# A change to a kernel

A Trainium2 kernel in Tile for eight cores. Each change is traced through the code before it is run; then its result is given, and at the end why.

## The inputs

From the reference program:

~~~python
kernel_name = 'mk_xattn_ffn_d1_seqx_r4_8b2873'
~~~

The reference program's inputs, by name, type and shape, before any split over the cores:

~~~text
x: bfloat16 [32, 128, 256]
ctx_768: bfloat16 [32, 128, 192]
L0_xattn_Wq: bfloat16 [256, 256]
L0_xattn_bq: bfloat16 [256]
L0_xattn_Wk: bfloat16 [192, 256]
L0_xattn_bk: bfloat16 [256]
L0_xattn_Wv: bfloat16 [192, 256]
L0_xattn_bv: bfloat16 [256]
L0_xattn_Wo: bfloat16 [256, 256]
L0_xattn_bo: bfloat16 [256]
L0_ffn_clip_x: bfloat16 [1]
L0_ffn_clip_down: bfloat16 [1]
L0_ffn_w_gate: bfloat16 [704, 256]
L0_ffn_w_up: bfloat16 [704, 256]
L0_ffn_w_down: bfloat16 [256, 704]
~~~

## The kernel

This version passes the check below.

~~~python
import numpy as np
from concourse.libnrt import get_dma_mask_from_physical, logical_to_physical_core_id
import concourse.tile as tile
from concourse import bass, mybir
F32 = mybir.dt.float32
BF16 = mybir.dt.bfloat16
I8 = mybir.dt.int8
AF = mybir.ActivationFunctionType
OP = mybir.AluOpType
AX = mybir.AxisListType
ET = mybir.EngineType
GROUPS = [list(range(8))]
B, T, C, CK, H, D, I = 4, 128, 256, 192, 16, 16, 704
NT = B * T
IR = I // 8
HR = C // 8
ITILES = [(t, 128) for t in range(5)] + [(5, 64)]
MAGIC = 12582912.0
EPS = 1e-5
def input_shard_spec():
    ax = ("core_a", "core_b", "hbm")
    return {
        "x": (ax, None, None),
        "ctx_768": (ax, None, None),
        "L0_ffn_w_gate": (ax, None),
        "L0_ffn_w_up": (ax, None),
        "L0_ffn_w_down": (ax, None),
    }
def kernel(tc, ins, outs):
    nc = tc.nc
    out = outs[0]
    from contextlib import ExitStack
    V, A, P, PE = nc.vector, nc.scalar, nc.gpsimd, nc.tensor
    with ExitStack() as es:
        cst = es.enter_context(tc.sbuf_pool(name="cst", bufs=1))
        sb = es.enter_context(tc.sbuf_pool(name="sb", bufs=1))
        wk = es.enter_context(tc.sbuf_pool(name="wk", bufs=3))
        es.enter_context(tc.manual_schedule(engines={ET.PE, ET.Activation, ET.DVE, ET.Pool, ET.SP}))
        xt = [cst.tile([128, 2, C], BF16, name=f"xt{h}") for h in range(2)]
        ct = [cst.tile([128, 2, CK], BF16, name=f"ct{h}") for h in range(2)]
        wq = cst.tile([128, 2, C], BF16, name="wq")
        bq = cst.tile([1, C], BF16, name="bq")
        wk_ = cst.tile([97, 2, C], BF16, name="wk_")
        wv_ = cst.tile([97, 2, C], BF16, name="wv_")
        wo = cst.tile([128, 2, C], BF16, name="wo")
        bo = cst.tile([128, C], BF16, name="bo")
        clips = cst.tile([1, 2], BF16, name="clips")
        wgu = cst.tile([IR, 2, C], BF16, name="wgu")
        wd = cst.tile([HR, I], BF16, name="wd")
        V.memset(bo[:], 0.0)
        A.dma_start(out=ct[0][:], in_=ins["ctx_768"][0:2].rearrange("b q c -> q b c"))
        nc.sync.dma_start(out=xt[0][:], in_=ins["x"][0:2].rearrange("b q c -> q b c"))
        A.dma_start(out=wk_[0:96, :, :], in_=ins["L0_xattn_Wk"].rearrange("(t p) n -> p t n", p=96))
        nc.sync.dma_start(out=wk_[96:97, 1, :], in_=ins["L0_xattn_bk"][None, :])
        nc.sync.dma_start(out=wq[:], in_=ins["L0_xattn_Wq"].rearrange("(t p) n -> p t n", p=128))
        nc.sync.dma_start(out=bq[:], in_=ins["L0_xattn_bq"][None, :])
        nc.sync.dma_start(out=wv_[0:96, :, :], in_=ins["L0_xattn_Wv"].rearrange("(t p) n -> p t n", p=96))
        nc.sync.dma_start(out=wv_[96:97, 1, :], in_=ins["L0_xattn_bv"][None, :])
        nc.sync.dma_start(out=ct[1][:], in_=ins["ctx_768"][2:4].rearrange("b q c -> q b c"))
        nc.sync.dma_start(out=xt[1][:], in_=ins["x"][2:4].rearrange("b q c -> q b c"))
        nc.sync.dma_start(out=wo[:], in_=ins["L0_xattn_Wo"].rearrange("(t p) n -> p t n", p=128))
        nc.sync.dma_start(out=bo[0:1, :], in_=ins["L0_xattn_bo"][None, :])
        A.preload_act_table_set("natural_log_exp_and_others")
        ident = cst.tile([128, 128], BF16, name="ident")
        identf = cst.tile([128, 128], F32, name="identf")
        mask = cst.tile([128, 2], F32, name="mask")
        warm = cst.tile([128, 512], BF16, name="warm")
        eps_t = cst.tile([128, 1], F32, name="eps_t")
        ones_b = cst.tile([1, 256], BF16, name="ones_b")
        ones_k = cst.tile([128, 128], BF16, name="ones_k")
        cT = sb.tile([97, 2, NT], BF16, name="cT")
        Va = sb.tile([128, B, H, D + 1], BF16, name="Va")
        P.memset(ident[:], 0.0)
        P.affine_select(ident[:], ident[:], [[-1, 128]], OP.not_equal, 1.0, 0, 1)
        V.memset(warm[:], 0.0)
        V.memset(cT[96:97, :, :], 1.0)
        V.memset(eps_t[:], EPS)
        V.memset(ones_b[:], 1.0)
        P.memset(ones_k[:], 1.0)
        V.tensor_reduce(
            mask[:], ident[:].rearrange("p (g a e) -> p a g e", g=4, a=2), AX.XY, OP.add
        )
        P.memset(Va[:, :, :, D : D + 1], 1.0)
        P.dma_start(out=wgu[:, 0, :], in_=ins["L0_ffn_w_gate"][:, :])
        P.dma_start(out=wgu[:, 1, :], in_=ins["L0_ffn_w_up"][:, :])
        P.dma_start(out=wd[:], in_=ins["L0_ffn_w_down"][:, :])
        P.dma_start(out=clips[:, 0:1], in_=ins["L0_ffn_clip_x"][None, :])
        P.dma_start(out=clips[:, 1:2], in_=ins["L0_ffn_clip_down"][None, :])
        P.tensor_copy(identf[:], ident[:])
        xn = sb.tile([128, B, C], BF16, name="xn")
        xnT = sb.tile([128, 2, NT], BF16, name="xnT")
        QT = sb.tile([128, 2, NT], BF16, name="QT")
        Km = sb.tile([128, 2, 2, NT], BF16, name="Km")
        st1 = sb.tile([128, B, 6], F32, name="st1")
        mv1 = sb.tile([128, B, 2], F32, name="mv1")
        rs1 = sb.tile([128, B], F32, name="rs1")
        qb = sb.tile([128, 2], F32, name="qb")
        kraw = sb.tile([128, 2, 2 * T], BF16, name="kraw")
        def rstd_of(rs, mv):
            A.activation(rs, mv, AF.Ln, bias=eps_t[:])
            A.activation(rs, rs, AF.Exp, scale=-0.5)
        x1 = sb.tile([128, B, C], F32, name="x1")
        xn2 = sb.tile([128, B, C], F32, name="xn2")
        amx = sb.tile([128, B + 1], F32, name="amx")
        wdq = sb.tile([HR, I], BF16, name="wdq")
        msg = sb.tile([128, 4, IR], BF16, name="msg")
        msgd = sb.tile([128, 6, HR], BF16, name="msgd")
        ev = sb.tile([128, 4, 8, IR], BF16, name="ev")
        evd = sb.tile([128, 8, 6, HR], BF16, name="evd")
        P.memset(msgd[:], 0.0)
        krow = cst.tile([1, 2, 128], F32, name="krow")
        xq = sb.tile([128, 2, NT], BF16, name="xq")
        xq8 = sb.tile([128, 2, NT], I8, name="xq8")
        xTs = sb.tile([128, 2, 2 * T], F32, name="xTs")
        hT = sb.tile([128, 6, NT], BF16, name="hT")
        amh = sb.tile([128, 2, 6], F32, name="amh")
        V.memset(amh[:], 0.0)
        V.memset(hT[64:128, 5, :], 0.0)
        psA = es.enter_context(tc.psum_pool(name="psA", bufs=1))
        if True:
            def ps(shape, dt, name, tag, bufs):
                return psA.tile(shape, dt, name=name, tag=tag, bufs=bufs)
            misc = lambda shape, dt, name: ps(shape, dt, name, "misc", 3)
            def warm_up(n, w, cols=512):
                for _ in range(n):
                    PE.matmul(w[:, 0:cols], lhsT=warm[:, 0:128], rhs=warm[:, 0:cols], start=True, stop=True)
            def ctx_T(h):
                p = misc([96, 2, 2 * T], BF16, "cps")
                for bb in range(2):
                    for kt in range(2):
                        PE.transpose(p[:, kt, bb * T : (bb + 1) * T], ct[h][:, bb, kt * 96 : (kt + 1) * 96], ident[:])
                A.copy(cT[0:96, :, h * 256 : (h + 1) * 256], p[:])
            def k_mm(h, p, t):
                hs = slice(h * 256, (h + 1) * 256)
                cs = slice(t * 128, (t + 1) * 128)
                PE.matmul(p, lhsT=wk_[0:96, 0, cs], rhs=cT[0:96, 0, hs], start=True, stop=False)
                PE.matmul(p, lhsT=wk_[:, 1, cs], rhs=cT[:, 1, hs], start=False, stop=True)
            def k_evac(h, p, t, par, act):
                o = Km[:, t, par, h * 256 : (h + 1) * 256]
                if act:
                    A.activation(o, p, AF.Copy, scale=mask[:, par : par + 1])
                else:
                    V.tensor_scalar(o, p, mask[:, par : par + 1], None, OP.mult)
            def v_mm(h):
                p = misc([128, 2, C], F32, "vps")
                for bb in range(2):
                    ts = slice((2 * h + bb) * T, (2 * h + bb + 1) * T)
                    PE.matmul(p[:, bb, :], lhsT=cT[0:96, 0, ts], rhs=wv_[0:96, 0, :], start=True, stop=False)
                    PE.matmul(p[:, bb, :], lhsT=cT[:, 1, ts], rhs=wv_[:, 1, :], start=False, stop=True)
                A.copy(Va[:, 2 * h : 2 * h + 2, :, 0:D], p[:].rearrange("p b (h d) -> p b h d", d=D))
            def ln1_stats(h, bb):
                V.bn_stats(st1[:, 2 * h + bb, :], xt[h][:, bb, :])
                V.bn_aggr(mv1[:, 2 * h + bb, :], st1[:, 2 * h + bb, :])
            def ln1_rstd(h):
                rstd_of(rs1[:, 2 * h : 2 * h + 2], mv1[:, 2 * h : 2 * h + 2, 1])
            def x_T(h, p, kt):
                for bb in range(2):
                    PE.transpose(p[:, bb * T : (bb + 1) * T], xn[:, 2 * h + bb, kt * 128 : (kt + 1) * 128], ident[:])
            def q_bias():
                p = ps([128, 2], F32, "qbp", "S", 3)
                for t in range(2):
                    PE.matmul(p[:, t : t + 1], lhsT=bq[:, t * 128 : (t + 1) * 128], rhs=ones_b[:, 0:1], start=True, stop=True)
                V.tensor_scalar(qb[:], p[:], 0.25, None, OP.mult)
            def q_mm(h, p, t):
                hs = slice(h * 256, (h + 1) * 256)
                cs = slice(t * 128, (t + 1) * 128)
                for kt in range(2):
                    PE.matmul(p, lhsT=wq[:, kt, cs], rhs=xnT[:, kt, hs], start=kt == 0, stop=kt == 1)
            U = {}
            def rows(u):
                b, r = divmod(u, 4)
                return slice(b * T, (b + 1) * T), slice(32 * r, 32 * r + 32)
            def scores(us, ut):
                mms = [[], []]
                for u in us:
                    U[u] = {"S": ps([128, 4, T], F32, "S", "S", 3)}
                for u in ut:
                    U[u]["ST"] = ps([128, 4, T], F32, "ST", "ST", 2)
                for t in range(2):
                    for u in us:
                        ts, rs_ = rows(u)
                        mms[t].append((U[u]["S"][:, 2 * t : 2 * t + 2, :], QT[rs_, t, ts], Km[rs_, t, :, ts], dict(start=True, stop=True)))
                    for j in (2 * t, 2 * t + 1):
                        for u in ut:
                            ts, rs_ = rows(u)
                            mms[t].append((
                                U[u]["ST"][:, j, :], Km[rs_, j // 2, j % 2, ts], QT[rs_, j // 2, ts],
                                dict(start=j == 0, stop=False, skip_group_check=True),
                            ))
                for o, l, r_, kw in mms[0] + mms[1]:
                    PE.matmul(o, lhsT=l, rhs=r_, **kw)
            def S_max(u):
                m = wk.tile([128, 4], BF16, name="m", bufs=4)
                V.tensor_reduce(m[:], U[u]["S"][:], AX.X, OP.max, negate=True)
                U[u]["m"] = m
            def m_mm(u):
                ST, m = U[u]["ST"], U[u]["m"]
                for j in range(4):
                    PE.matmul(
                        ST[:, j, :], lhsT=m[:, j : j + 1].to_broadcast([128, 128]), rhs=ident[:],
                        start=False, stop=True, skip_group_check=True,
                    )
            def exp(u):
                PT = wk.tile([128, 4, T], BF16, name="PT", bufs=4)
                A.activation(PT[:], U[u]["ST"][:], AF.Exp)
                U[u]["PT"] = PT
            O, X = {}, {}
            def PV(u):
                b, r = divmod(u, 4)
                if r == 0:
                    O[b] = misc([128, H, D + 1], F32, "O")
                for j in range(4):
                    h = 8 * (j // 2) + 2 * r + (j % 2)
                    PE.matmul(O[b][:, h, :], lhsT=U[u]["PT"][:, j, :], rhs=Va[:, b, h, :], start=True, stop=True)
            def c1_rec(b):
                rec = wk.tile([128, H, 1], F32, name="rec")
                V.reciprocal(rec[:], O[b][:, :, D : D + 1])
                X.setdefault(b, {})["rec"] = rec
            def c1_mul(b):
                On = wk.tile([128, H, D], BF16, name="On")
                V.tensor_tensor(On[:], O[b][:, :, 0:D], X[b]["rec"][:].to_broadcast([128, H, D]), OP.mult)
                X[b]["On"] = On
            def c2(b):
                p = misc([128, 2, T], BF16, "oT_ps")
                oT = wk.tile([128, 2, T], BF16, name="oT")
                On = X[b]["On"][:].rearrange("p h d -> p (h d)")
                for t in range(2):
                    PE.transpose(p[:, t, :], On[:, t * 128 : (t + 1) * 128], ident[:])
                A.copy(oT[:], p[:])
                X[b]["oT"] = oT
            def c3a(b):
                xp = misc([128, C], F32, "xp")
                PE.matmul(xp[:], lhsT=ident[:], rhs=xt[b // 2][:, b % 2, :], start=True, stop=False)
                PE.matmul(xp[:], lhsT=ones_k[:], rhs=bo[:], start=False, stop=False)
                X.setdefault(b, {})["xp"] = xp
            def c3b(b):
                for t in range(2):
                    PE.matmul(X[b]["xp"][:], lhsT=X[b]["oT"][:, t, :], rhs=wo[:, t, :], start=False, stop=t == 1)
            def c4_stats(b):
                X[b]["st"] = wk.tile([128, 6], F32, name="st2")
                V.bn_stats(X[b]["st"][:], X[b]["xp"][:])
            def c4_aggr(b):
                X[b]["mv"] = wk.tile([128, 2], F32, name="mv2")
                V.bn_aggr(X[b]["mv"][:], X[b]["st"][:])
            def c4_copy(b):
                A.copy(x1[:, b, :], X[b]["xp"][:])
            def c4_rstd(b):
                rs2 = wk.tile([128, 1], F32, name="rs2")
                rstd_of(rs2[:], X[b]["mv"][:, 1:2])
                X[b]["rs"] = rs2
            def c4_nb(b):
                nb2 = wk.tile([128, 1], F32, name="nb2")
                V.tensor_scalar(nb2[:], X[b]["mv"][:, 0:1], -1.0, X[b]["rs"][:], OP.mult, OP.mult)
                X[b]["nb"] = nb2
            def c4_xn2(b):
                P.tensor_scalar(xn2[:, b, :], x1[:, b, :], X[b]["rs"][:], X[b]["nb"][:], OP.mult, OP.add)
            def c4_max(b):
                V.tensor_reduce(amx[:, b : b + 1], xn2[:, b, :], AX.X, OP.max, apply_absolute_value=True)
            W = {}
            am = wk.tile([IR, 3], F32, name="am_w", bufs=1)
            sc = wk.tile([IR, 3], F32, name="sc_w", bufs=1)
            inv = wk.tile([IR, 3], F32, name="inv_w", bufs=1)
            V.memset(am[:], 1.0)
            def w_absmax_gu():
                V.tensor_reduce(am[:, 0:2], wgu[:], AX.X, OP.max, apply_absolute_value=True)
            def w_absmax_d():
                V.tensor_reduce(am[0:HR, 2:3], wd[:], AX.X, OP.max, apply_absolute_value=True)
            def w_scale():
                V.tensor_scalar(sc[:], am[:], 1.0 / 127.0, None, OP.mult)
            def w_inv():
                V.reciprocal(inv[:], sc[:])
            gq = sb.tile([IR, 2, C], BF16, name="gq")
            def w_quant():
                for g in range(2):
                    tmp = wk.tile([IR, C], F32, name="tmp_gu", bufs=2)
                    P.tensor_scalar(tmp[:], wgu[:, g, :], inv[:, g : g + 1], MAGIC, OP.mult, OP.add)
                    P.tensor_scalar(gq[:, g, :], tmp[:], -MAGIC, sc[:, g : g + 1], OP.add, OP.mult)
                tmp = wk.tile([HR, I], F32, name="tmp_d", bufs=1)
                P.tensor_scalar(tmp[:], wd[:], inv[0:HR, 2:3], MAGIC, OP.mult, OP.add)
                P.tensor_scalar(wdq[:], tmp[:], -MAGIC, sc[0:HR, 2:3], OP.add, OP.mult)
            def w_T():
                p = misc([128, 4, IR], BF16, "wps")
                for g in range(2):
                    for kt in range(2):
                        PE.transpose(p[:, 2 * g + kt, :], gq[:, g, kt * 128 : (kt + 1) * 128], ident[0:IR, 0:IR])
                A.copy(msg[:], p[:])
            def w_Td():
                p = misc([128, 6, HR], BF16, "wpd")
                for t, n in ITILES:
                    PE.transpose(p[0:n, t, :], wdq[:, t * 128 : t * 128 + n], ident[0:HR, 0:HR])
                A.copy(msgd[:, 0:5, :], p[:, 0:5, :])
                A.copy(msgd[0:64, 5, :], p[0:64, 5, :])
            def w_send():
                with tc.collective(replica_groups=GROUPS, shared_outs=[ev[:], evd[:]], sems=2) as cc:
                    r0, r1 = cc.sems
                    inc = cc.remote_dma_broadcast_einops(ev[:], msg[:], remote_sem=r0, repeat="R p g f -> S p g R f")
                    incd = cc.remote_dma_broadcast_einops(evd[:], msgd[:], remote_sem=r1, repeat="R p t f -> S p R t f")
                    cc.wait_inc(r0, inc, acquire=[ev[:]])
                    cc.wait_inc(r1, incd, acquire=[evd[:]])
            wps = ps([128, 512], F32, "warmp", "ST", 2)
            warm_up(6, wps)
            cp = [misc([96, 2 * T], BF16, "cps") for _ in range(2)]
            for kt in range(2):
                for bb in range(2):
                    PE.transpose(cp[kt][:, bb * T : (bb + 1) * T], ct[0][:, bb, kt * 96 : (kt + 1) * 96], ident[:])
            warm_up(1, wps)
            ln1_stats(0, 0)
            ln1_stats(0, 1)
            ln1_rstd(0)
            A.copy(cT[0:96, 0, 0:256], cp[0][:])
            V.tensor_copy(cT[0:96, 1, 0:256], cp[1][:])
            for bb in range(2):
                V.tensor_scalar(xn[:, bb, :], xt[0][:, bb, :], mv1[:, bb, 0:1], rs1[:, bb : bb + 1], OP.subtract, OP.mult)
            kp = [ps([128, 2 * T], F32, "kps", "S", 3) for _ in range(2)]
            k_mm(0, kp[0][:], 0)
            k_mm(0, kp[1][:], 1)
            for par in range(2):
                k_evac(0, kp[0][:], 0, par, True)
            xp_ = [misc([128, 2 * T], BF16, "xps") for _ in range(2)]
            x_T(0, xp_[0], 0)
            x_T(0, xp_[1], 1)
            V.tensor_copy(xnT[:, 0, 0:256], xp_[0][:])
            A.copy(xnT[:, 1, 0:256], xp_[1][:])
            qp = [misc([128, 2 * T], F32, "qps"), ps([128, 2 * T], F32, "qps2", "S", 3)]
            warm_up(1, wps)
            q_bias()
            for par in range(2):
                k_evac(0, kp[1][:], 1, par, False)
            for t in range(2):
                q_mm(0, qp[t][:], t)
            A.activation(QT[:, 0, 0:256], qp[0][:], AF.Identity, bias=qb[:, 0:1], scale=0.25)
            V.tensor_scalar(QT[:, 1, 0:256], qp[1][:], 0.25, qb[:, 1:2], OP.mult, OP.add)
            v_mm(0)
            def bn1(b):
                V.bn_stats(st1[:, b, :], xt[b // 2][:, b % 2, :])
            def ag1(b):
                V.bn_aggr(mv1[:, b, :], st1[:, b, :])
            def xn1(b):
                V.tensor_scalar(xn[:, b, :], xt[b // 2][:, b % 2, :], mv1[:, b, 0:1], rs1[:, b : b + 1], OP.subtract, OP.mult)
            kinv = cst.tile([1, 2], F32, name="kinv")
            def k0():
                A.activation(kinv[:], clips[:], AF.Exp, scale=-1.0)
            def k1():
                V.tensor_scalar(kinv[:], kinv[:], 127.0, 127.0, OP.mult, OP.add)
            def k2():
                V.reciprocal(kinv[:], kinv[:])
            def k3():
                V.tensor_copy(krow[:], kinv[:].unsqueeze(2).to_broadcast([1, 2, 128]))
            def run(tab, u):
                for f, *args in tab.get(u, []):
                    f(*args)
            def k_half1():
                p = misc([128, 2, 2 * T], F32, "kps1")
                for t in range(2):
                    k_mm(1, p[:, t, :], t)
                A.copy(kraw[:], p[:])
                for par in range(2):
                    P.tensor_scalar(Km[:, :, par, 256:512], kraw[:], mask[:, par : par + 1], None, OP.mult)
            def x_half1():
                p = misc([128, 2, 2 * T], BF16, "xps1")
                for kt in range(2):
                    x_T(1, p[:, kt, :], kt)
                A.copy(xnT[:, :, 256:512], p[:])
            def q_half1():
                p = misc([128, 2, 2 * T], F32, "qps1")
                for t in range(2):
                    q_mm(1, p[:, t, :], t)
                for t in range(2):
                    A.activation(QT[:, t, 256:512], p[:, t, :], AF.Identity, bias=qb[:, t : t + 1], scale=0.25)
            EARLY = {0: [(ctx_T, 1)]}
            LATE = {
                0: [(k_half1,), (bn1, 2), (bn1, 3), (ag1, 2), (ag1, 3), (ln1_rstd, 1)],
                1: [(xn1, 2), (xn1, 3), (x_half1,), (w_absmax_gu,)],
                2: [(q_half1,), (c1_rec, 0), (c1_mul, 0), (c2, 0), (c3a, 0), (w_scale,)],
                3: [(c3b, 0), (c4_copy, 0), (v_mm, 1), (w_absmax_d,), (w_scale,), (k0,), (w_inv,), (w_quant,)],
                4: [(c4_stats, 0), (c1_rec, 1), (c4_aggr, 0), (c1_mul, 1), (k1,), (c2, 1), (c3a, 1), (c4_rstd, 0)],
                5: [(c3b, 1), (c4_nb, 0), (c4_xn2, 0), (k2,), (c4_copy, 1), (w_T,), (k3,)],
                6: [(c1_rec, 2), (c4_stats, 1), (c1_mul, 2), (c4_aggr, 1), (c2, 2), (c3a, 2), (c4_rstd, 1), (w_Td,), (w_send,)],
                7: [(c3b, 2), (c4_nb, 1), (c4_xn2, 1), (c4_max, 0)],
            }
            scores((0, 1), (0, 1))
            for p in range(8):
                a_, b_ = 2 * p, 2 * p + 1
                S_max(a_)
                S_max(b_)
                if p:
                    PV(a_ - 2)
                    PV(a_ - 1)
                run(EARLY, p)
                scores((a_ + 2, b_ + 2) if p < 7 else (), (a_, b_) if p else ())
                m_mm(a_)
                exp(a_)
                m_mm(b_)
                exp(b_)
                run(LATE, p)
            PV(14)
            b = 3
            c3a(b)
            PV(15)
            xT = [ps([128, 2, 2 * T], F32, "xT", "ST", 2) for _ in range(2)]
            def xn2_T(b):
                for t in range(2):
                    PE.transpose(xT[b // 2][:, t, (b % 2) * T : (b % 2 + 1) * T], xn2[:, b, t * 128 : (t + 1) * 128], identf[:])
            def c4_xn2_act(b):
                A.activation(xn2[:, b, :], X[b]["xp"][:], AF.Identity, bias=X[b]["nb"][:], scale=X[b]["rs"][:])
            wps = ps([128, 512], F32, "warmp", "S", 3)
            c1_rec(b)
            c1_mul(b)
            c4_stats(2)
            c4_aggr(2)
            xn2_T(0)
            warm_up(2, wps)
            c2(b)
            c4_rstd(2)
            c4_copy(2)
            c4_nb(2)
            c4_xn2_act(2)
            warm_up(1, wps)
            c3b(b)
            warm_up(5, wps)
            xn2_T(1)
            c4_stats(b)
            c4_max(1)
            c4_aggr(b)
            mm = wk.tile([128, 2], F32, name="mm", bufs=1)
            c4_rstd(b)
            V.tensor_reduce(mm[:, 0:1], X[b]["xp"][:], AX.X, OP.max)
            V.tensor_reduce(mm[:, 1:2], X[b]["xp"][:], AX.X, OP.min)
            V.tensor_scalar(amx[:, 3:5], mm[:], X[b]["mv"][:, 0:1], X[b]["rs"][:], OP.subtract, OP.mult)
            c4_max(2)
            xn2_T(2)
            warm_up(5, wps)
            c4_nb(b)
        def max_send(am, nm, behind):
            mine = cst.tile([1, 1], F32, name="mine" + nm)
            every = cst.tile([1, 8], F32, name="every" + nm)
            a1 = cst.tile([128, 1], F32, name="a1" + nm)
            V.tensor_reduce(a1[:], am, AX.X, OP.max, apply_absolute_value=True)
            behind()
            p1 = ps([1, 128], F32, "p1", "S", 3)
            PE.transpose(p1[:], a1[:], identf[:])
            V.tensor_reduce(mine[:], p1[:], AX.X, OP.max)
            with tc.collective(replica_groups=GROUPS, shared_outs=[every[:]], sems=1) as cc:
                (recv,) = cc.sems
                inc = cc.remote_dma_broadcast_einops(every[:], mine[:], remote_sem=recv, repeat="R p f -> S p (R f)")
                cc.wait_inc(recv, inc, acquire=[every[:]])
            return every
        def max_scale(every, k, nm):
            p2 = ps([128, 8], F32, "p2", "S", 3)
            PE.matmul(p2[:], lhsT=k, rhs=every[:], start=True, stop=True)
            s = cst.tile([128, 1], F32, name="s" + nm)
            inv = cst.tile([128, 1], F32, name="inv" + nm)
            V.tensor_reduce(s[:], p2[:], AX.X, OP.max)
            V.reciprocal(inv[:], s[:])
            return s, inv
        def behind_x():
            c4_xn2_act(3)
            A.copy(xTs[:], xT[0][:])
            c4_copy(3)
            A.preload_act_table(AF.Silu)
        everyx = max_send(amx[:], "x", behind_x)
        xn2_T(3)
        warm_up(1, wps)
        sx, invx = max_scale(everyx, krow[:, 0, :], "x")
        warm_up(4, wps)
        V.tensor_scalar(xq8[:, :, 0:256], xTs[:], invx[:], None, OP.mult)
        V.tensor_copy(xq[:, :, 0:256], xq8[:, :, 0:256])
        A.activation(xq8[:, :, 256:512], xT[1][:], AF.Copy, scale=invx[:])
        A.copy(xq[:, :, 256:512], xq8[:, :, 256:512])
        hmin = wk.tile([128, NT], BF16, name="hmin", bufs=1)
        if True:
            def h_min(t, n):
                V.tensor_scalar(hmin[0:n, :], hT[0:n, t, :], 1.0, None, OP.mult, OP.min, accum_out=amh[0:n, 1, t : t + 1])
            for t, n in ITILES:
                G = ps([128, NT], F32, "G", *(("S", 3) if t < 3 else ("ST", 2) if t < 5 else ("S", 3)))
                Up = misc([128, NT], F32, "Up")
                isl = slice(t * 128, t * 128 + n)
                for g, Pt in ((0, G), (1, Up)):
                    for hs in (slice(0, 256), slice(256, 512)) if t == 0 else (slice(0, 512),):
                        for kt in range(2):
                            PE.matmul(
                                Pt[0:n, hs], lhsT=ev[:, 2 * g + kt, :, :].rearrange("p r f -> p (r f)")[:, isl],
                                rhs=xq[:, kt, hs], start=kt == 0, stop=kt == 1,
                            )
                sg = wk.tile([128, NT], F32, name="sg")
                A.activation(sg[0:n, :], G[0:n, :], AF.Silu, scale=sx[0:n, :])
                V.tensor_tensor_reduce(
                    hT[0:n, t, :], Up[0:n, :], sg[0:n, :], sx[0:n, :], -3.0e38, OP.mult, OP.max, accum_out=amh[0:n, 0, t : t + 1]
                )
                if t:
                    h_min(t - 1, 128)
            h_min(5, 64)
        ot = sb.tile([128, B, C], BF16, name="ot")
        every = sb.tile([128, 8, B, C], BF16, name="every")
        hq8 = sb.tile([128, 6, NT], I8, name="hq8")
        hq = sb.tile([128, 6, NT], BF16, name="hq")
        if True:
            wps = ps([128, 512], F32, "warmp", "S", 3)
            warm_up(7, wps)
            everyh = max_send(amh[:].rearrange("p a t -> p (a t)"), "h", lambda: None)
            warm_up(3, wps)
            sh, invh = max_scale(everyh, krow[:, 1, :], "h")
            warm_up(6, wps)
            yps = []
            for b in range(B):
                ts = slice(b * T, (b + 1) * T)
                V.tensor_scalar(hq8[:, :, ts], hT[:, :, ts], invh[:], None, OP.mult)
                A.copy(hq[:, 0:4, ts], hq8[:, 0:4, ts])
                P.tensor_copy(hq[:, 4:6, ts], hq8[:, 4:6, ts])
                yp = ps([128, C], F32, "yp", *(("misc", 3) if b < 3 else ("ST", 2)))
                for t, n in ITILES:
                    PE.matmul(yp[:], lhsT=hq[0:n, t, ts], rhs=evd[0:n, :, t, :], start=t == 0, stop=t == 5)
                yps.append(yp)
            for b in range(B):
                V.scalar_tensor_tensor(ot[:, b, :], yps[b][:], sh[:], x1[:, b, :], OP.mult, OP.add)
            out_b = out.rearrange("(r b) q c -> b q r c", b=B)
            with tc.collective(replica_groups=GROUPS, shared_outs=[every[:]], sems=B) as cc:
                for arm in tc.SwitchCoreId([ET.Pool, ET.SP, ET.Activation], n=128):
                    r = arm.logical % 8
                    phys = [logical_to_physical_core_id(arm.logical - r + k, arm.node_id_4) for k in range(8)]
                    masks = [get_dma_mask_from_physical(p, phys[0]) for p in phys]
                    if r == 0:
                        cc.wait_entry_barrier(synchronizes=[])
                    for b in range(B):
                        if r:
                            cc.remote_dma(
                                every[:, r, b, :], ot[:, b, :], remote_sem=cc.sems[b],
                                pid=phys[0] % 8, routing_id=arm.pa.rid, dma_engine_mask=masks[r],
                            )
                        else:
                            inc = sum(bin(m).count("1") for m in masks[1:])
                            cc.wait_inc(cc.sems[b], inc, acquire=[every[:, :, b, :]])
                            A.dma_start(out=out[b], in_=ot[:, b, :])
                            nc.sync.dma_start(out=out_b[b][:, 1:8, :], in_=every[:, 1:8, b, :])
~~~

## The check

Each version is built for the chip and then run in the instruction-level simulator with its race detector on. The run must end, and the outputs must be finite and agree with the reference within bounds. A version can fail by a data race, a semaphore race, a deadlock, NaN or inf, wrong values, a read of memory that it has not written, or a refusal by the build. The simulator fills memory that was never written with NaN and refuses most reads of bytes that still belong to an earlier tile. Tile gives a tile its slot at its first write; tiles of one tag take their slots in the order in which the code first writes them, while other ready work may be reordered; a deadlock over slots is found when the kernel is built.

## Change 1, to the kernel above

~~~diff
--- before.py
+++ after.py
@@ -50,6 +50,7 @@
         V.memset(bo[:], 0.0)
         A.dma_start(out=ct[0][:], in_=ins["ctx_768"][0:2].rearrange("b q c -> q b c"))
         nc.sync.dma_start(out=xt[0][:], in_=ins["x"][0:2].rearrange("b q c -> q b c"))
+        nc.sync.dma_start(out=xt[1][:], in_=ins["x"][2:4].rearrange("b q c -> q b c"))
         A.dma_start(out=wk_[0:96, :, :], in_=ins["L0_xattn_Wk"].rearrange("(t p) n -> p t n", p=96))
         nc.sync.dma_start(out=wk_[96:97, 1, :], in_=ins["L0_xattn_bk"][None, :])
         nc.sync.dma_start(out=wq[:], in_=ins["L0_xattn_Wq"].rearrange("(t p) n -> p t n", p=128))
@@ -57,7 +58,6 @@
         nc.sync.dma_start(out=wv_[0:96, :, :], in_=ins["L0_xattn_Wv"].rearrange("(t p) n -> p t n", p=96))
         nc.sync.dma_start(out=wv_[96:97, 1, :], in_=ins["L0_xattn_bv"][None, :])
         nc.sync.dma_start(out=ct[1][:], in_=ins["ctx_768"][2:4].rearrange("b q c -> q b c"))
-        nc.sync.dma_start(out=xt[1][:], in_=ins["x"][2:4].rearrange("b q c -> q b c"))
         nc.sync.dma_start(out=wo[:], in_=ins["L0_xattn_Wo"].rearrange("(t p) n -> p t n", p=128))
         nc.sync.dma_start(out=bo[0:1, :], in_=ins["L0_xattn_bo"][None, :])
         A.preload_act_table_set("natural_log_exp_and_others")
@@ -120,7 +120,7 @@
         if True:
             def ps(shape, dt, name, tag, bufs):
                 return psA.tile(shape, dt, name=name, tag=tag, bufs=bufs)
-            misc = lambda shape, dt, name: ps(shape, dt, name, "misc", 3)
+            misc = lambda shape, dt, name: ps(shape, dt, name, "misc", 2)
             def warm_up(n, w, cols=512):
                 for _ in range(n):
                     PE.matmul(w[:, 0:cols], lhsT=warm[:, 0:128], rhs=warm[:, 0:cols], start=True, stop=True)
@@ -208,7 +208,7 @@
             def PV(u):
                 b, r = divmod(u, 4)
                 if r == 0:
-                    O[b] = misc([128, H, D + 1], F32, "O")
+                    O[b] = ps([128, H, D + 1], F32, "O", "O", 1)
                 for j in range(4):
                     h = 8 * (j // 2) + 2 * r + (j % 2)
                     PE.matmul(O[b][:, h, :], lhsT=U[u]["PT"][:, j, :], rhs=Va[:, b, h, :], start=True, stop=True)
@@ -297,6 +297,12 @@
                     incd = cc.remote_dma_broadcast_einops(evd[:], msgd[:], remote_sem=r1, repeat="R p t f -> S p R t f")
                     cc.wait_inc(r0, inc, acquire=[ev[:]])
                     cc.wait_inc(r1, incd, acquire=[evd[:]])
+            def bn1(b):
+                V.bn_stats(st1[:, b, :], xt[b // 2][:, b % 2, :])
+            def ag1(b):
+                V.bn_aggr(mv1[:, b, :], st1[:, b, :])
+            def xn1(b):
+                V.tensor_scalar(xn[:, b, :], xt[b // 2][:, b % 2, :], mv1[:, b, 0:1], rs1[:, b : b + 1], OP.subtract, OP.mult)
             wps = ps([128, 512], F32, "warmp", "ST", 2)
             warm_up(6, wps)
             cp = [misc([96, 2 * T], BF16, "cps") for _ in range(2)]
@@ -307,36 +313,37 @@
             ln1_stats(0, 0)
             ln1_stats(0, 1)
             ln1_rstd(0)
+            bn1(2)
             A.copy(cT[0:96, 0, 0:256], cp[0][:])
             V.tensor_copy(cT[0:96, 1, 0:256], cp[1][:])
-            for bb in range(2):
-                V.tensor_scalar(xn[:, bb, :], xt[0][:, bb, :], mv1[:, bb, 0:1], rs1[:, bb : bb + 1], OP.subtract, OP.mult)
+            xn1(0)
+            xn1(1)
+            bn1(3)
             kp = [ps([128, 2 * T], F32, "kps", "S", 3) for _ in range(2)]
             k_mm(0, kp[0][:], 0)
-            k_mm(0, kp[1][:], 1)
-            for par in range(2):
-                k_evac(0, kp[0][:], 0, par, True)
             xp_ = [misc([128, 2 * T], BF16, "xps") for _ in range(2)]
             x_T(0, xp_[0], 0)
             x_T(0, xp_[1], 1)
+            k_mm(0, kp[1][:], 1)
+            warm_up(1, wps)
+            q_bias()
+            k_evac(0, kp[0][:], 0, 0, True)
             V.tensor_copy(xnT[:, 0, 0:256], xp_[0][:])
             A.copy(xnT[:, 1, 0:256], xp_[1][:])
-            qp = [misc([128, 2 * T], F32, "qps"), ps([128, 2 * T], F32, "qps2", "S", 3)]
-            warm_up(1, wps)
-            q_bias()
-            for par in range(2):
-                k_evac(0, kp[1][:], 1, par, False)
+            k_evac(0, kp[0][:], 0, 1, True)
+            k_evac(0, kp[1][:], 1, 0, False)
+            ag1(2)
+            ag1(3)
+            k_evac(0, kp[1][:], 1, 1, False)
+            qp = [misc([128, 2 * T], F32, "qps"), ps([128, 2 * T], F32, "qps2", "O", 1)]
             for t in range(2):
                 q_mm(0, qp[t][:], t)
             A.activation(QT[:, 0, 0:256], qp[0][:], AF.Identity, bias=qb[:, 0:1], scale=0.25)
             V.tensor_scalar(QT[:, 1, 0:256], qp[1][:], 0.25, qb[:, 1:2], OP.mult, OP.add)
+            ln1_rstd(1)
+            xn1(2)
+            xn1(3)
             v_mm(0)
-            def bn1(b):
-                V.bn_stats(st1[:, b, :], xt[b // 2][:, b % 2, :])
-            def ag1(b):
-                V.bn_aggr(mv1[:, b, :], st1[:, b, :])
-            def xn1(b):
-                V.tensor_scalar(xn[:, b, :], xt[b // 2][:, b % 2, :], mv1[:, b, 0:1], rs1[:, b : b + 1], OP.subtract, OP.mult)
             kinv = cst.tile([1, 2], F32, name="kinv")
             def k0():
                 A.activation(kinv[:], clips[:], AF.Exp, scale=-1.0)
@@ -367,15 +374,15 @@
                     q_mm(1, p[:, t, :], t)
                 for t in range(2):
                     A.activation(QT[:, t, 256:512], p[:, t, :], AF.Identity, bias=qb[:, t : t + 1], scale=0.25)
-            EARLY = {0: [(ctx_T, 1)]}
+            EARLY = {0: [(ctx_T, 1), (x_half1,)]}
             LATE = {
-                0: [(k_half1,), (bn1, 2), (bn1, 3), (ag1, 2), (ag1, 3), (ln1_rstd, 1)],
-                1: [(xn1, 2), (xn1, 3), (x_half1,), (w_absmax_gu,)],
-                2: [(q_half1,), (c1_rec, 0), (c1_mul, 0), (c2, 0), (c3a, 0), (w_scale,)],
-                3: [(c3b, 0), (c4_copy, 0), (v_mm, 1), (w_absmax_d,), (w_scale,), (k0,), (w_inv,), (w_quant,)],
-                4: [(c4_stats, 0), (c1_rec, 1), (c4_aggr, 0), (c1_mul, 1), (k1,), (c2, 1), (c3a, 1), (c4_rstd, 0)],
-                5: [(c3b, 1), (c4_nb, 0), (c4_xn2, 0), (k2,), (c4_copy, 1), (w_T,), (k3,)],
-                6: [(c1_rec, 2), (c4_stats, 1), (c1_mul, 2), (c4_aggr, 1), (c2, 2), (c3a, 2), (c4_rstd, 1), (w_Td,), (w_send,)],
+                0: [(k_half1,), (q_half1,), (w_absmax_gu,)],
+                1: [(w_absmax_d,), (w_scale,), (v_mm, 1), (k0,)],
+                2: [(c1_rec, 0), (w_inv,), (c1_mul, 0), (k1,), (c2, 0), (c3a, 0), (w_quant,)],
+                3: [(c3b, 0), (k2,)],
+                4: [(c1_rec, 1), (c4_stats, 0), (c1_mul, 1), (c4_copy, 0), (c4_aggr, 0), (c2, 1), (c3a, 1), (c4_rstd, 0), (k3,)],
+                5: [(c3b, 1), (c4_nb, 0), (c4_xn2, 0), (w_T,)],
+                6: [(c1_rec, 2), (c4_stats, 1), (c1_mul, 2), (c4_copy, 1), (c4_aggr, 1), (w_Td,), (w_send,), (c2, 2), (c3a, 2), (c4_rstd, 1)],
                 7: [(c3b, 2), (c4_nb, 1), (c4_xn2, 1), (c4_max, 0)],
             }
             scores((0, 1), (0, 1))
@@ -473,7 +480,7 @@
                 V.tensor_scalar(hmin[0:n, :], hT[0:n, t, :], 1.0, None, OP.mult, OP.min, accum_out=amh[0:n, 1, t : t + 1])
             for t, n in ITILES:
                 G = ps([128, NT], F32, "G", *(("S", 3) if t < 3 else ("ST", 2) if t < 5 else ("S", 3)))
-                Up = misc([128, NT], F32, "Up")
+                Up = ps([128, NT], F32, "Up", *(("misc", 2) if t % 3 < 2 else ("O", 1)))
                 isl = slice(t * 128, t * 128 + n)
                 for g, Pt in ((0, G), (1, Up)):
                     for hs in (slice(0, 256), slice(256, 512)) if t == 0 else (slice(0, 512),):
@@ -507,7 +514,7 @@
                 V.tensor_scalar(hq8[:, :, ts], hT[:, :, ts], invh[:], None, OP.mult)
                 A.copy(hq[:, 0:4, ts], hq8[:, 0:4, ts])
                 P.tensor_copy(hq[:, 4:6, ts], hq8[:, 4:6, ts])
-                yp = ps([128, C], F32, "yp", *(("misc", 3) if b < 3 else ("ST", 2)))
+                yp = ps([128, C], F32, "yp", *(("misc", 2) if b < 2 else ("O", 1) if b == 2 else ("ST", 2)))
                 for t, n in ITILES:
                     PE.matmul(yp[:], lhsT=hq[0:n, t, ts], rhs=evd[0:n, :, t, :], start=t == 0, stop=t == 5)
                 yps.append(yp)
~~~

### Trace

1. The hunks, in order.
 (a) The load of `xt[1]` moves up the SP queue, behind `xt[0]`.
 (b) The tag `misc` goes from 3 slots to 2.
 (c) `O[b]` leaves `misc` for a new tag `O` with 1 slot.
 (d) `bn1`, `ag1` and `xn1` are defined earlier.
 (e) The prologue is reordered: batch 2 and 3 statistics, `ln1_rstd(1)` and `xn1(2)`, `xn1(3)` come before the loop, `k_mm` for t=1 comes after the x transposes, and `qps2` moves from `S` to `O`.
 (f) `EARLY` and `LATE` are rearranged.
 (g) `Up` alternates over `misc`, `misc`, `O`.
 (h) `yp` uses `misc` for b<2, `O` for b=2, and `ST` for b=3.

2. PSUM space. Before: misc 3 + S 3 + ST 2 = 8 banks. After: misc 2 + S 3 + ST 2 + O 1 = 8. The Trainium skill gives 8 banks of 2 KiB per partition. The largest misc tiles, `kps1`, `qps1`, `vps` and `Up`, hold 2·256·4 = 2048 bytes, and `O` holds 16·17·4 = 1088. Each fits a bank, so space is not the concern.

3. Hunk (a): does any consumer run before the load is issued? `bn1(2)` reads `xt[1]` in the prologue, long after `nc.sync.dma_start(out=xt[1][:]...`. The tile and the source slice are unchanged, and only the queue position moves. Closed by that line.

4. Hunk (e), producers. `xn1(2)` reads `mv1[:, 2, 0:1]`, written by `ag1(2)`, which reads `st1[:, 2, :]` from `bn1(2)`. It also reads `rs1[:, 2:3]`, written by `ln1_rstd(1)` through `mv1[:, 2:4, 1]`, after both `ag1` calls. All are emitted in the order bn1, ag1, ln1_rstd, xn1. `rs1` columns 0:2 are written separately by `ln1_rstd(0)` before `xn1(0)`. No unwritten byte is read.

5. Hunk (e), slots. Every engine is in `manual_schedule`, so each keeps the code's order.
 misc: `cp[0]` and `cp[1]` fill both slots. The two `xps` tiles need the copies of `cp[0]` on A and `cp[1]` on V, both emitted earlier. `qps` takes the slot of `xp_[0]`, whose reader `V.tensor_copy(xnT[:, 0, 0:256], ...)` is earlier. `vps` takes the slot of `xp_[1]`, read by `A.copy(xnT[:, 1, 0:256], ...)`, also earlier.
 S: `kps`, `kps`, `qbp` occupy three slots; the first score tiles come after the read of `qbp` in `q_bias` and after all four `k_evac` calls.
 ST: `warmp` takes one slot, and its last warm-up precedes `scores((0, 1), (0, 1))`.
 `qps2` in `O` is read by the `QT[:, 1, 0:256]` evacuation before PV(0).
 Nothing here waits on something behind itself.

6. Hunk (c), tag `O` by hand. PV(0) to PV(3) run at p=1 and 2, and `c1_rec`/`c1_mul` for 0 are in LATE[2]. O[1] is first written by PV(4) at p=3. PV(7) is at p=4 and `c1_mul(1)` is in LATE[4]; O[2] starts with PV(8) at p=5. `c1_mul(2)` is in LATE[6], and O[3] starts with PV(12) at p=7. In each case the last reader is emitted before the next first write. `c1_mul(3)` precedes the `Up` of t=2. One slot suffices.

7. Hunk (f), misc in the first trips.
 p=0: `cps` replaces `qps` (read by the QT activation), and `xps1` replaces `vps` (read by the Va copy). LATE[0]: `kps1` replaces `cps`, and `qps1` replaces `xps1`.
 p=1: `vps` of half 1 replaces `kps1`, whose reader is `A.copy(kraw...)`.
 p=2: `oT_ps` of 0 replaces `qps1`, and `xp` of 0 replaces `vps`.
 Each replaced tile's last reader is already emitted.
 The data also holds: `x_half1` has `xn` 2 and 3 from step 4, and `q_half1` has `xnT[:, :, 256:512]`.

8. Hunk (f), weights and clips. Order: `w_absmax_gu` (0), `w_absmax_d`, `w_scale` (1), `w_inv`, `w_quant` (2), `w_T` (5), `w_Td`, `w_send` (6). `w_scale` now runs once, after both absmax calls, so `sc` is complete. `k0`, `k1`, `k2`, `k3` fall in trips 1, 2, 3, 4. `krow` is ready for `max_scale`. These orders hold.

9. Hunk (f), misc in trips 3 to 6, where `xp` lives across trips.
 p=4: `c4_stats(0)` and `c4_copy(0)` are emitted before `c2(1)` and `c3a(1)`, so `oT_ps` of 1 and `xp` of 1 find both slots free. The passing list had `c4_copy(1)` earlier too; here the copy was moved ahead of the allocation precisely for this.
 p=5: `xp` of 1 holds one slot, and `wps` takes the other after the copy of `oT` 1.
 p=6: `c4_stats(1)` and `c4_copy(1)` precede `wpd`; then `oT_ps` of 2 follows the msg copy and `xp` of 2 follows the msgd copies.
 Here too every release lies behind earlier instructions. After p=6, `xp` of 2 is live and `oT_ps` of 2 has been copied.

10. The tail, which the diff does not touch. Does batch 3 get the same care? After the loop come `PV(14)` and `c3a(3)`. `c3a(3)` first-writes `xp` of 3, which takes the slot of `oT_ps` 2. Now `misc` holds `xp` of 2 and `xp` of 3, both slots full.
 Then, in order: `c1_rec(b)`, `c1_mul(b)`, `c4_stats(2)`, `c4_aggr(2)`, `xn2_T(0)`, two warm-ups, `c2(b)`, `c4_rstd(2)`, `c4_copy(2)`, `c4_nb(2)`, `c4_xn2_act(2)`.
 `c2(3)` needs a third misc slot: `p = misc([128, 2, T], BF16, "oT_ps")`.

11. Can either slot come free before that write?
 `xp` of 3 is not released: `c3b(b)` still writes it, and `c3b` needs `X[3]["oT"]`, which comes from `c2(3)` itself.
 `xp` of 2 is still to be read by `A.copy(x1[:, b, :], X[b]["xp"][:])` in `c4_copy(2)` and by `A.activation(xn2[:, b, :], X[b]["xp"][:], ...)` in `c4_xn2_act(2)`. Both stand on A after `A.copy(oT[:], p[:])` of `c2(3)`. Activation is in the `manual_schedule`, which keeps the code's order, so they cannot pass that copy.
 The copy waits for the PE transposes into `p`, the transposes wait for a misc slot, and the slot waits for `c4_copy(2)` and `c4_xn2_act(2)` behind the copy. The circle is closed.

12. Was the same order harmless with three slots? Before, `O[3]`, `xp` of 2 and `xp` of 3 filled `misc`, and `oT_ps` of 3 replaced `O[3]`, released by `c1_mul(3)`, which comes before `c2(3)`. Moving `O` to its own bank took that exit away. The new `O` slot cannot serve a `misc` tile.

13. Hunks (g) and (h), briefly. `Up` order is misc, misc, O, misc, misc, O; the t=3 tile waits for the t=0 reduce, emitted earlier. `yp` takes two misc, one O and one ST slot, all four alive until the final loop, and each tag has room. No further fault.

14. Weighing. The circle in step 11 depends on no timing: both orders are fixed by the code under the manual schedule. Data producers and the other slot exchanges hold, so no race or unwritten read comes ahead of it. The forecast is a slot deadlock on `misc` at `c2(3)`, to be found while the kernel is built.

Verdict before the run: it deadlocks (chance of passing: 3 in 100).

### Result

The version deadlocked.

~~~text
concourse.bass_interp.DeadlockException: Deadlock detected!
Tile oT_ps_741 (needed by I-743, InstMatmult from kernel.py::228) is waiting for a slot of tag 'misc' of pool 'psA' (bufs=2); all of that tag's slots are held by xp_668, xp_719.
If the tiles on a line above must be live at the same time, raise bufs= for their tag or give some of them another tag.
Core 0, ins I-744, InstMatmult from kernel.py::228 deadlocked waiting for instruction I-743, InstMatmult from kernel.py::228 to start in instruction I-744
Core 0, ins I-745, InstTensorCopy from kernel.py::229 deadlocked waiting for instruction I-744, InstMatmult from kernel.py::228 to complete in instruction I-745
Core 0, ins I-745, InstTensorCopy from kernel.py::229 deadlocked waiting for instruction I-743, InstMatmult from kernel.py::228 to complete in instruction I-745
Core 0, ins I-747, InstActivation from kernel.py::100 deadlocked waiting for instruction I-745, InstTensorCopy from kernel.py::229 to start in instruction I-747
Core 0, ins I-748, InstActivation from kernel.py::101 deadlocked waiting for instruction I-747, InstActivation from kernel.py::100 to complete in instruction I-748
Core 0, ins I-749, InstTensorCopy from kernel.py::246 deadlocked waiting for instruction I-748, InstActivation from kernel.py::101 to start in instruction I-749
Core 0, ins I-751, InstTensorScalarPtr from kernel.py::253 deadlocked waiting for instruction I-748, InstActivation from kernel.py::101 to complete in instruction I-751
Core 0, ins I-752, InstActivation from kernel.py::412 deadlocked waiting for instruction I-748, InstActivation from kernel.py::101 to complete in instruction I-752
Core 0, ins I-752, InstActivation from kernel.py::412 deadlocked waiting for instruction I-751, InstTensorScalarPtr from kernel.py::253 to complete in instruction I-752
Core 0, ins I-752, InstActivation from kernel.py::412 deadlocked waiting for instruct
~~~

## Trying a fix

Steps 10 to 12 already found it. oT_ps_741 is `p` of `c2(3)`; I-743 and I-745 are its transpose and copy. I-749 is `c4_copy(2)`, I-752 `c4_xn2_act(2)`, queued behind; likely xp_668 and xp_719 are `xp` of 2 and 3. Batch 3's `oT_ps` needs another tag.

~~~diff
--- before.py
+++ after.py
@@ -222,5 +222,5 @@
                 X[b]["On"] = On
             def c2(b):
-                p = misc([128, 2, T], BF16, "oT_ps")
+                p = ps([128, 2, T], BF16, "oT_ps", *(("misc", 2) if b < 3 else ("S", 3)))
                 oT = wk.tile([128, 2, T], BF16, name="oT")
                 On = X[b]["On"][:].rearrange("p h d -> p (h d)")
~~~

After the loop every `S_max` is emitted, so `S` serves `warmp` and `oT_ps` of 3 from its three slots, leaving one for `p1`. The copy in `c2(3)` then no longer needs either `xp`. The total stays 8 banks, and the tile fills 512 bytes. Later, `p2` and `G` reuse slots whose readers are emitted earlier; `Up` finds both `xp` tiles read. The remaining risk is a hidden fault in the rearranged trips. Chance of passing: 92 in 100.

The patched version passed the check.

The pass confirms that nothing else in the change deadlocks or races under the check; it was not run on a chip. The patch cures the fault and adds no undue order: `misc` keeps two slots, `O` keeps its own, and `c3a(3)` stays early. It gives up one `S` slot for a time. By the code's order, moving `c3a(3)` behind `c2(3)` should be another mend; it was not run. No hunk was tested alone, so none is proven singly.

## Why change 1 failed

The rule, stated under the check, is that a tile takes its slot at its first write, so a tag whose slots are all held blocks that write. It becomes a deadlock where the last use of every holder waits for that write. Here the last readers of `xp` of 2 are queued on ScalarE behind the copy of `oT_ps`, and `xp` of 3 is still to be written by `c3b(3)`, which needs that copy's result. Before the change the third `misc` slot held `O[3]`, which `c1_mul(3)` released before `c2(3)`.

On a chip. The build stops while the instructions are being ordered, so no program exists and nothing reaches a chip.

The trace in hindsight. Step 11 decided it: three tiles need two `misc` slots, and the releases stand behind the waiting copy.

Step 9 is false in "here the copy was moved ahead of the allocation precisely for this". The copies moved later: `c4_copy(0)` went from trip 3 to trip 4 and `c4_copy(1)` from trip 5 to trip 6. They still precede the later `misc` writes in those trips, so the slot finding stands.

The deadlock by itself settles nothing about values or races. The pass of the patched version supports steps 3 to 8 and 13, whose lines the patch leaves as they were.

To carry over. When a pool tag loses a slot and one of its tiles gets its own tag, recount the live tiles at every later first write, the code after the loop included, and ask whether at least one holder's last use can finish without the waiting write, following both the order of each engine and the data.
